# A change to a kernel

A Trainium2 kernel in raw Bass. Each change is traced through the code before it is run; then its result is given, and at the end why.

## The inputs

From the reference program:

~~~python
kernel_name = 'mk_macaron_d1_jaxref_r8_3c3bdf'
~~~

The reference program's inputs, by name, type and shape:

~~~text
L0_attn_x: float32 [1, 1024, 256]
L0_attn_Wq: float32 [256, 256]
L0_attn_bq: float32 [256]
L0_attn_Wk: float32 [256, 64]
L0_attn_bk: float32 [64]
L0_attn_Wv: float32 [256, 64]
L0_attn_bv: float32 [64]
L0_attn_Wo: float32 [256, 256]
L0_attn_bo: float32 [256]
L0_ffn_gate_w: float32 [16, 256]
L0_ffn_sgate_w: float32 [1, 256]
L0_ffn_w13: float32 [16, 352, 256]
L0_ffn_w2: float32 [16, 256, 176]
L0_ffn_shared_gate_up_w: float32 [1408, 256]
L0_ffn_shared_down_w: float32 [256, 704]
~~~

## The kernel

This version passes the check below. Parts that the changes do not touch are left out, as marked.

~~~python
import concourse.bass as bass
from concourse import mybir
from contextlib import ExitStack
F32, F16, BF16, I32 = mybir.dt.float32, mybir.dt.float16, mybir.dt.bfloat16, mybir.dt.int32
ALU, ACT, AX = mybir.AluOpType, mybir.ActivationFunctionType, mybir.AxisListType
P = 128
T, D = 1024, 256
TT = T // P
KC = D // P
NE, FE, FS = 16, 176, 704
TOPK = 4
FEXP = NE * FE
MX = FEXP // P
MT = -(-(FEXP + FS) // P)
FR = FEXP + FS - (MT - 1) * P
assert 2 * FR == P
NS = MT - MX
NX = T * 4 // P + NE - 1
FB = FE - P
WGU = 2 * KC * FE
WE_N = 2 * WGU + 4 * D
OFF_A, OFF_B = 2 * WGU, 2 * WGU + 2 * D
NST = 4
CAP = T + P
XR = D + NE + 16
PACK = 6
NG_E = 4
WC = 3 * D
NG = NE + 1
NC = 2
CH = T // NC
TPC = TT // NC
NP = TT // 2
NH, NKV, HD = 32, 8, 8
GQ = NH // NKV
QW, KW = NH * HD, NKV * HD
QKV = QW + 2 * KW
ROW = 32
GLO = P // ROW
GHI = NKV // GLO
EPS = 1e-5
WS = 64.0
NEG = -1.0e30
SCALE = HD ** -0.5
RING = 3
NA = 3
ORDER = (0, 1, 3, 4, 7, 6, 5, 2)
LEAN = {("m", 1): 0.25, ("st", 2): -0.5, ("f2b", 0): 0.25, ("q1", 2): -0.5, ("q1", 0): 1.0, ("f2b", 2): -0.5,
# ... lines 49 to 51 left out
UH = NH // GHI
AHEAD = 1
NROT = 4
LN_TILES = (TPC, 2)
LOW_POOL = (0, 1, 2, 3, 4, 5)
OUT_DVE = (3, 6)
LN_BASE = (0, 2, 6)
RINGED = ("pj", "kx", "q1", "m", "q2", "f1", "f2b", "f3")
def max_pieces(t):
    first, rest, out = min(t + 1, 4), max(t - 3, 0), []
    for h in range(0, NH, 4):
        out += [(i, 4 // first, 0, first) for i in range(h, h + 4, 4 // first)]
        if rest:
            out += [(i, 4 // rest, 4, rest) for i in range(h, h + 4, 4 // rest)]
    return out
def attention_schedule():
    PE, DVE, ACTE, POOL = range(4)
# ... lines 69 to 72 left out
    for i, t in enumerate(ORDER):
        streams[0].append(("q1", i))
        pieces = max_pieces(t)
        for n, piece in enumerate(pieces):
# ... lines 77 to 80 left out
            if (n + 1) % (len(pieces) // GHI) == 0:
# ... lines 82 to 85 left out
                else:
                    late.append(u)
    n, last = 0, None
    for i, t in enumerate(ORDER):
        for g in range(GHI):
# ... lines 91 to 158 left out
    def start(i, engine):
        e, j, cost, after, _ = queue[i][engine][at[i][engine]]
        begin = free[engine]
        if j:
            if (e, j - 1) not in ended:
                return None
            begin = max(begin, ended[e, j - 1] + 0.15)
        after = [a for a in after if a[1] >= 0]
        if j == 0 and e[0] in RINGED and len(ring) >= RING:
            after.append(ring[len(ring) - RING])
        for a in after:
            if a not in done:
                return None
            begin = max(begin, done[a])
        return begin
    while any(at[i][n] < len(queue[i][n]) for i in range(len(streams)) for n in range(4)):
        ready = []
        for i in range(len(streams)):
            for engine in range(4):
                if at[i][engine] < len(queue[i][engine]):
                    begin = start(i, engine)
                    if begin is not None:
                        lean = LEAN.get((queue[i][engine][at[i][engine]][0][0], engine), 0)
                        ready.append((begin - lean, i, engine, begin))
        _, i, engine, begin = min(ready)
        e, j, cost, _, final = queue[i][engine][at[i][engine]]
# ... lines 185 to 198 left out
def staging_jobs():
    jobs = [("S", s) for s in range(NS)]
    for g, pairs in enumerate(((0, 2, 4), (6, 8, 10), (12, 14, 16), (18, 20))):
        jobs += [("P", m) for m in pairs] + [("A", g), ("B", g)]
    return jobs + [("Q", k) for k in range(KC)] + [("V", 0)]
def expert_spans(m):
    f, out = m * P, []
    while f < (m + 1) * P:
        e, i = divmod(f, FE)
        n = min(FE - i, (m + 1) * P - f)
        out.append((e, i, f - m * P, n))
        f += n
    return out
def build(nc, x_in, w_in, gate_in, qkvo_in, bias_in, rope_in, ident_in, mask_in, out):
    ctx = ExitStack()
    with ctx:
        def sb(name, shape, dt):
            return ctx.enter_context(nc.sbuf_tensor(name, shape, dt))
        def sem(name):
            return ctx.enter_context(nc.semaphore(name))
        psum = ctx.enter_context(nc.psum_tensor("psum", [P, 8 * 512], F32))
        bank = [psum[:, 512 * i:512 * (i + 1)] for i in range(8)]
        xg_dram = nc.dram_tensor("xg_dram", (NE * CAP + P, XR), F32).ap()
        acc_dram = [[nc.dram_tensor(f"acc_dram{f}{a}", (T + P, D), F32).ap() for a in range(NA)] for f in range(2)]
# ... lines 223 to 237 left out
        xn = R1[:, 0:2048].rearrange("p (t d) -> p t d", t=TT)
        row_f = R1[:, 2048:2048 + TT * XR].rearrange("p (t n) -> p t n", t=TT)
        row_i = R1[:, 2048:2048 + TT * XR].bitcast(I32).rearrange("p (t n) -> p t n", t=TT)
        row_h = R1[:, 2048:2048 + TT * XR].bitcast(F16).rearrange("p (t n) -> p t n", t=TT)
        x_hl = row_h[:, :, 0:2 * D].rearrange("p t (a d) -> p t a d", a=2)
        cf = row_f[:, :, D:D + NE]
        token = row_i[:, :, D + NE:XR]
        v = R1[:, 0:2048].rearrange("p (s c n) -> p s c n", s=2, c=NC)
# ... lines 246 to 269 left out
        vals = sb("vals", [P, TT, NKV, 32], F32)
        early = vals[:, :, :, :].rearrange("p t g n -> p (t g n)")[:, 0:(TOPK - 1) * XR]
        early_f = early.rearrange("p (i n) -> p i n", n=XR)
        early_i = early.bitcast(I32).rearrange("p (i n) -> p i n", n=XR)
# ... lines 274 to 295 left out
        tab_p = o_tok[0:1, 128:144].bitcast(I32)
        o_hl = sb("o_hl", [P, 2, D], F16)
        oTT = sb("oTT", [P, 2, KC, P], F16)
        st = sb("st", [P, TT, 6], F32)
        mv = sb("mv", [P, TT, 2], F32)
        sd = sb("sd", [P, TT], F32)
        rs = sb("rs", [P, TT], F32)
        lg = sb("lg", [P, TT, NG], F32)
        mx = sb("mx", [P, TT], F32)
        ex = sb("ex", [P, TT, NG], F32)
        zeros2 = ex[:, :, :].rearrange("p t n -> p (t n)")[:, 0:P]
        den = sb("den", [P, TT, 2], F32)
        rden = sb("rden", [P, TT, 2], F32)
        pr = sb("pr", [P, TT, NE + TOPK], F32)
        top = sb("top", [P, TT, 8], F32)
        rest = sb("rest", [P, TT, NE + TOPK], F32)
        coef = sb("coef", [P, 4], F32)
        add_to = sb("add_to", [P, 8], I32)
        coef_of = sb("coef_of", [P, NE], F32)
        ones = sb("ones", [P, P], F16)
        below = sb("below", [P, P], F16)
        e_row = sb("e_row", [P, NE], F32)
        step128 = sb("step128", [P, TT], F32)
        index = sb("index", [P, NX + 1], F32)
        place = sb("place", [P, PACK], F32)
        s_x = [sem(f"s_x{t}") for t in range(TT)]
        s_const = sem("s_const")
        s_late = sem("s_late")
        s_w = [sem(f"s_w{i}") for i in range(NST)]
        s_dve = sem("s_dve")
        s_pool = sem("s_pool")
        s_iota = sem("s_iota")
        s_whi = sem("s_whi")
        s_wlo = sem("s_wlo")
        s_ghi = sem("s_ghi")
        s_glo = sem("s_glo")
        s_var = sem("s_var")
        s_sd = sem("s_sd")
        s_xn = sem("s_xn")
        s_xh = sem("s_xh")
        s_xl = [sem(f"s_xl{h}") for h in range(2)]
        s_xps = sem("s_xps")
        s_xT = sem("s_xT")
        s_xTd = sem("s_xTd")
        s_lg = sem("s_lg")
        s_d = sem("s_d")
        s_ex = sem("s_ex")
        s_sel = sem("s_sel")
        s_rank = sem("s_rank")
        s_rank_read = sem("s_rank_read")
        s_slot = sem("s_slot")
        s_tab = sem("s_tab")
        s_pad_src = sem("s_pad_src")
        s_tab_p = sem("s_tab_p")
        s_zero = [sem(f"s_zero{f}") for f in range(2)]
        s_token = sem("s_token")
        s_coef = sem("s_coef")
        s_scat = [sem(f"s_scat{i}") for i in range(TOPK)]
        s_pad = sem("s_pad")
        s_laid = sem("s_laid")
        s_gu = [sem(f"s_gu{c}") for c in range(NC)]
        s_sg = [sem(f"s_sg{c}") for c in range(NC)]
        s_v = [sem(f"s_v{c}") for c in range(NC)]
        s_hhi = [sem(f"s_hhi{c}") for c in range(NC)]
        s_hlo = [sem(f"s_hlo{c}") for c in range(NC)]
        s_y = [sem(f"s_y{c}") for c in range(NC)]
        s_shared = sem("s_shared")
        s_xg = [sem(f"s_xg{i}") for i in range(8)]
        s_xgp = sem("s_xgp")
        s_xgT = sem("s_xgT")
        s_gue = sem("s_gue")
        s_sge = sem("s_sge")
        s_he = sem("s_he")
        s_hhie = sem("s_hhie")
        s_hloe = sem("s_hloe")
        s_hp = sem("s_hp")
        s_hTe = sem("s_hTe")
        s_ye = sem("s_ye")
        s_ysb = sem("s_ysb")
        s_add = [sem(f"s_add{i}") for i in range(NA)]
        s_acc_first = [sem(f"s_acc_first{g}") for g in range(NP)]
        s_acc_next = [sem(f"s_acc_next{g}") for g in range(NP)]
        s_acc = [sem(f"s_acc{g}") for g in range(NP)]
        s_zero_src = sem("s_zero_src")
        s_w_zero = sem("s_w_zero")
        s_hagain = sem("s_hagain")
        s_comb = sem("s_comb")
        s_ident = sem("s_ident")
        s_out = sem("s_out")
        s_ready = sem("s_ready")
        s_swap = sem("s_swap")
        s_rot = sem("s_rot")
        s_qkhi = sem("s_qkhi")
        s_qklo = sem("s_qklo")
        s_fill = [sem(f"s_fill{i}") for i in range(RING)]
        s_free = [sem(f"s_free{i}") for i in range(RING)]
        s_m = sem("s_m")
        s_st = sem("s_st")
        s_exp = sem("s_exp")
        s_pv = sem("s_pv")
        s_oT = sem("s_oT")
        s_ohi = sem("s_ohi")
        s_olo = sem("s_olo")
        N_CONST, N_LATE = 2 * 16, 2 * 16
        jobs = staging_jobs()
        events, dve_events, act_events, pool_events = attention_schedule()
        values_done = sum(e[0] == "pv" for e in events)
        low_done = [2 * TPC + len(LOW_POOL), 2 * TPC + TT - len(LOW_POOL)]
        assert events[:2] == [("pj", 0), ("pj", 1)]
        turn = {e: n for n, e in enumerate(e for e in events if e[0] in RINGED)}
        last_m = {2 * e[2] + e[3][0] // UH: e for e in events if e[0] == "m"}
        ring_bank = [bank[4], bank[5], bank[7]]
        unit_end = {e[2]: e[1] + 1 for e in events if e[0] == "pv"}
        x_bank, gu_bank, h_bank, y_bank = bank[2:4], bank[0:2], bank[4:6], bank[6:8]
        def filled(eng, e):
            eng.wait_ge(s_fill[turn[e] % RING], turn[e] // RING + 1)
            return ring_bank[turn[e] % RING]
        def taken(eng, e):
            eng.wait_ge(s_free[turn[e] % RING], turn[e] // RING + 1)
        def lows_up_to(p):
            own = p in LOW_POOL
            return s_xl[0 if own else 1], 2 * TPC + sum((q in LOW_POOL) == own for q in range(p + 1))
        def transposed_out(eng, p):
            if p in OUT_DVE:
                eng.wait_ge(s_xTd, sum(q in OUT_DVE for q in range(p + 1)))
            else:
                eng.wait_ge(s_xT, 2 * TT + sum(q not in OUT_DVE for q in range(p + 1)))
        def free_of(e):
            return s_free[turn[e] % RING]
        def tile_rows(n, kind):
            s = n % NX
            rows, first = {F32: (row_f, early_f), F16: (row_h, early_h), I32: (row_i, early_i)}[kind]
            return first[:, s, :] if s < TOPK - 1 else rows[:, n % 8, :]
        def adds_up_to(n):
            return 16 * (n // NA + 1)
        def loads_up_to(j):
            return j // NST + 1
        def job_parts(j, part):
            kind, i = jobs[j]
            src = stage[:, j % NST, :]
            if kind == "S":
                return [(W_sh[:, part, i, :], src[:, 0:WC])]
            if kind == "Q":
                return [(qkvo_h[:, part, i, :], src[:, 0:QKV + D])]
            if kind == "V":
                return [(bias_h[0:1, part, :], src[0:1, 0:QKV + D])]
            if kind == "P":
                out = []
                for half in range(2):
                    tile = src[:, half * 2 * D:(half + 1) * 2 * D].rearrange("p (u k n) -> p k u n", u=2, k=KC)
                    for e, f, c, n in expert_spans(i + half):
                        to = W_ex[:, e, part * WGU:(part + 1) * WGU].rearrange("p (k u f) -> p k u f", k=KC, u=2)
                        out += [(to[:, k, :, f:f + n], tile[:, k, :, c:c + n]) for k in range(KC)]
                return out
            off = OFF_A if kind == "A" else OFF_B
            at = [(0, P)] if kind == "A" else [(64, FB)] if part else [(0, 64), (64, FB)]
            return [(W_ex[r:r + rows, NG_E * i:NG_E * (i + 1), off + part * D:off + (part + 1) * D],
                     src[0:rows].rearrange("p (e n) -> p e n", e=NG_E)) for r, rows in at]
        def jobs_of_position(s, c):
            counts = (1, 1, 1, 2, 2, 2, 2, 2, 2, 2, 2, 1)
            first = 1 + sum(counts[:2 * s + c])
            return range(first, first + counts[2 * s + c])
        job_of_tile = {1: 21, 3: 22, 5: 23, 7: 24, 13: 25, 15: 26, 16: 27}
        group_jobs = [max(j for j, job in enumerate(jobs) if job == ("B", g)) + 1 for g in range(NE // NG_E)]
        block = ctx.enter_context(nc.Block())
        w_rows = w_in.rearrange("m p n -> (m p) n")[:, 2 * D:3 * D]
        def load_job(eng, j):
            kind, i = jobs[j]
            to, done = stage[:, j % NST, :], s_w[j % NST]
            if kind == "S":
                eng.dma_start(to[:, 0:WC], w_in[MX + i]).then_inc(done, 16)
            elif kind == "Q":
                eng.dma_start(to[:, 0:QKV + D], qkvo_in[:, i, :]).then_inc(done, 16)
            elif kind == "V":
                eng.dma_start(to[0:1, 0:QKV + D], bias_in[0:1, :]).then_inc(done, 16)
            elif kind == "P":
                eng.dma_start(to.rearrange("p (m n) -> p m n", m=2),
                              w_in[i:i + 2, :, 0:2 * D].rearrange("m p n -> p m n")).then_inc(done, 16)
            else:
                rows = w_rows[NG_E * i * FE:NG_E * (i + 1) * FE, :].rearrange("(e f) n -> f e n", e=NG_E)
                to = to.rearrange("p (e n) -> p e n", e=NG_E)
                if kind == "A":
                    eng.dma_start(to, rows[0:P]).then_inc(done, 16)
                else:
                    eng.dma_start(to[0:FB], rows[P:FE]).then_inc(done, 16)
        @block.sync
        def _(sp):
            def load_tokens(f, s):
                n = f * NX + s
                if s == 0:
                    sp.wait_ge(s_tab, f + 1)
                    sp.wait_ge(s_pad, 16 * (NE + 1))
                if s < TOPK:
                    sp.wait_ge(s_scat[TOPK - 1 - s], 16 * TT * (f + 1))
                if n >= 8:
                    sp.wait_ge(s_xgp, n - 7)
                    sp.wait_ge(s_coef, n - 7)
                r = sp.value_load(tab_r[0:1, s:s + 1], min_val=0, max_val=NE * CAP)
                sp.dma_start(tile_rows(n, F32), xg_dram[bass.ds(r, P), :]).then_inc(s_xg[n % 8], 16)
            def fill_pads():
                sp.wait_ge(s_pad_src, 1)
                sp.dma_start(xg_dram[NE * CAP:NE * CAP + P, :], pad_f).then_inc(s_pad, 16)
                sp.wait_ge(s_tab_p, 1)
                for k in range(TOPK):
                    sp.wait_ge(s_scat[k], 16 * TT)
                for e in range(NE):
                    r = sp.value_load(tab_p[0:1, e:e + 1], min_val=0, max_val=NE * CAP - P)
                    sp.dma_start(xg_dram[bass.ds(r, P), :], pad_f).then_inc(s_pad, 16)
            def lay_pads(e):
                sp.dma_start(xg_dram[e * CAP:(e + 1) * CAP, :].rearrange("(j p) d -> p j d", p=P),
                             pad_f.unsqueeze(1).to_broadcast([P, CAP // P, XR])).then_inc(s_laid, 16)
            def clear_first(a):
                sp.dma_start(acc_dram[0][a].rearrange("(t p) d -> p t d", p=P),
                             zeros.unsqueeze(1).to_broadcast([P, TT + 1, D])).then_inc(s_zero[0], 16)
            def clear_second(i):
                a, half = i // 2, slice(i % 2 * P, (i % 2 + 1) * P)
                sp.dma_start(acc_dram[1][a][:, half].rearrange("(t p) d -> p t d", p=P),
                             zeros2.unsqueeze(1).to_broadcast([P, TT + 1, P])).then_inc(s_zero[1], 16)
            def load_sums(f):
                last = f * NX + NX - 1
                sp.wait_ge(s_ye, last + 1)
                for i, n in enumerate((last - 2, last - 1, last)):
                    sp.wait_ge(s_add[n % NA], adds_up_to(n))
                    done = (s_acc_first, s_acc_next, s_acc)[i]
                    for g in range(NP):
                        rows = acc_dram[f][n % NA][g * 2 * P:(g + 1) * 2 * P, :].rearrange("(t p) d -> p t d", p=P)
                        sp.dma_start(acc[(2, 0, 1)[i]][:, 2 * g:2 * g + 2, :], rows).then_inc(done[g], 16)
            xv = x_in.rearrange("(t p) d -> t p d", p=P)
            for t in range(TT):
                sp.dma_start(x_res[:, t, :], xv[t]).then_inc(s_x[t], 16)
                if t == TPC - 1:
                    sp.dma_start(ident[:], ident_in).then_inc(s_const, 16)
                    sp.dma_start(gate_f[:], gate_in).then_inc(s_const, 16)
                if t >= TT - 2:
                    load_job(sp, t - TT + 2)
            for j in range(2, NST):
                load_job(sp, j)
            sp.dma_start(maskf, mask_in).then_inc(s_late, 16)
            sp.dma_start(rope[:], rope_in).then_inc(s_late, 16)
            fill_pads()
            ov = out.rearrange("(t p) d -> p t d", p=P)
            for f in range(2):
                if f:
                    sp.wait_ge(s_zero_src, 1)
                    for e in range(NE):
                        sp.wait_ge(s_m, max(e, 1))
                        if e < 2 * NA:
                            clear_second(e)
                        lay_pads(e)
                for s in range(NX):
                    load_tokens(f, s)
                    if f == 0 and 3 <= s < 3 + NA:
                        clear_first(s - 3)
                load_sums(f)
            for g in range(NP):
                pair = slice(2 * g, 2 * g + 2)
                sp.wait_ge(s_comb, NP + g + 1)
                sp.dma_start(ov[:, pair, :], x_res[:, pair, :]).then_inc(s_out, 16)
            sp.wait_ge(s_out, 16 * NP)
        @block.gpsimd
        def _(pool):
            def constants():
                nc.gpsimd.iota(e_row[:], pattern=[[CAP, NE]], base=1, channel_multiplier=0,
                               allow_small_or_imprecise_dtypes=True)
                nc.gpsimd.iota(step128[:], pattern=[[P, TT]], base=0, channel_multiplier=0,
                               allow_small_or_imprecise_dtypes=True)
                nc.gpsimd.iota(index[:], pattern=[[1, NX + 1]], base=0, channel_multiplier=0,
                               allow_small_or_imprecise_dtypes=True)
                for j in range(PACK):
                    nc.gpsimd.memset(place[:, j:j + 1], float(NE ** j))
                nc.gpsimd.memset(ones[:], 1.0)
                nc.gpsimd.memset(zeros, 0.0).then_inc(s_pool, 1)
                pool.wait_ge(s_pool, 1)
                nc.gpsimd.affine_select(out=below[:], in_=ones[:], pattern=[[1, P]], compare_op=ALU.is_gt, fill=0.0,
                                        base=0, channel_multiplier=-1).then_inc(s_iota, 1)
            def attention_tiles(s):
                if s == 18:
                    pool.wait_ge(s_wlo, len(jobs))
                    nc.gpsimd.memset(kT[:, 0:NKV // 2, :].rearrange("p g n -> p (g n)").bitcast(F32), 0.0)
                elif s == 24:
                    nc.gpsimd.memset(kT[:, NKV // 2:NKV, :].rearrange("p g n -> p (g n)").bitcast(F32), 0.0)
                elif s == 28:
                    nc.gpsimd.memset(kaug[:], 0.0)
                    nc.gpsimd.memset(vals[:], 0.0).then_inc(s_pool, 1)
                elif s == 30:
                    nc.gpsimd.memset(zeros2, 0.0).then_inc(s_zero_src, 1)
                elif s == 32:
                    pool.wait_ge(s_pool, 2)
                    nc.gpsimd.memset(kaug[:, :, :, 24:26], 1.0)
                    nc.gpsimd.memset(vals[:, :, :, HD:HD + 1], 1.0).then_inc(s_ready, 1)
            def pad_rows():
                nc.gpsimd.memset(pad_f[:, 0:D + NE], 0.0)
                nc.gpsimd.iota(pad_f[:, D + NE:XR].bitcast(I32), pattern=[[0, XR - D - NE]], base=T,
                               channel_multiplier=1).then_inc(s_pad_src, 1)
            def token_numbers():
                nc.gpsimd.iota(token, pattern=[[P, TT], [0, XR - D - NE]], base=0,
                               channel_multiplier=1).then_inc(s_token, 1)
            def low_parts(r):
                for t in range(TPC):
                    if r == 1 and t == 2:
                        pool.wait_ge(s_comb, NP)
                        nc.gpsimd.memset(qaug[:, :, :, 24:32], 0.0).then_inc(s_ready, 1)
                    pool.wait_ge(s_xh, r * TT + t + 1)
                    nc.gpsimd.tensor_tensor(x_hl[:, t, 1, :], xn[:, t, :], x_hl[:, t, 0, :],
                                            ALU.subtract).then_inc(s_xl[0], 1)
            def scatter(f):
                pool.wait_ge(s_token, f + 1)
                pool.wait_ge(s_slot, f + 1)
                for h in range(2):
                    pool.wait_ge(s_xl[h], low_done[h] if f else TPC)
                if f:
                    pool.wait_ge(s_laid, 16 * NE)
                for k in reversed(range(TOPK)):
                    for t in range(TT):
                        nc.gpsimd.indirect_dma_start(
                            xg_dram, bass.IndirectOffsetOnAxis(ap=slot[:, t, k:k + 1], axis=0),
                            row_f[:, t, :], None).then_inc(s_scat[k], 16)
            def add_up(f, s):
                n = f * NX + s
                pool.wait_ge(s_ysb, n + 1)
                if s == 0:
                    pool.wait_ge(s_zero[f], 32 * NA if f else 16 * NA)
                if n >= NA:
                    pool.wait_ge(s_add[n % NA], adds_up_to(n - NA))
                nc.gpsimd.indirect_dma_start(
                    acc_dram[f][n % NA], bass.IndirectOffsetOnAxis(ap=add_to[:, n % 8:n % 8 + 1], axis=0),
                    y_sb[:, n % 4, :], None, compute_op=ALU.add).then_inc(s_add[n % NA], 16)
            constants()
            token_numbers()
            pad_rows()
            nc.gpsimd.memset(W_ex[:, :, OFF_B + D:WE_N].bitcast(F32), 0.0).then_inc(s_w_zero, 1)
            low_parts(0)
            scatter(0)
            for s in range(NX):
                add_up(0, s)
                attention_tiles(s)
            low_parts(1)
            for _, p in pool_events:
                pool.wait_ge(s_xh, 2 * TT + p + 1)
                nc.gpsimd.tensor_tensor(x_hl[:, ORDER[p], 1, :], xn[:, ORDER[p], :], x_hl[:, ORDER[p], 0, :],
                                        ALU.subtract).then_inc(s_xl[0], 1)
            token_numbers()
            scatter(1)
            for s in range(NX):
                add_up(1, s)
        @block.scalar
        def _(act):
            def weights_high(j):
                act.wait_ge(s_w[j % NST], 16 * loads_up_to(j))
                parts = job_parts(j, 0)
                for to, src in parts:
                    ins = nc.scalar.activation(to, src, ACT.Copy, scale=WS)
                ins.then_inc(s_whi, 1)
                if j >= 1 and j + NST - 1 < len(jobs):
                    act.wait_ge(s_wlo, j)
                    load_job(act, j + NST - 1)
            def layer_norm(r):
                def deviation(g):
                    act.wait_ge(s_var, LN_BASE[r] + g + 1)
                    part = slice(g * LN_TILES[r], (g + 1) * LN_TILES[r])
                    nc.scalar.activation(sd[:, part], mv[:, part, 1], ACT.Sqrt).then_inc(s_sd, 1)
                def high_part(t):
                    act.wait_ge(s_xn, r * TT + t + 1)
                    nc.scalar.activation(x_hl[:, t, 0, :], xn[:, t, :], ACT.Copy).then_inc(s_xh, 1)
                def evacuate(t):
                    act.wait_ge(s_xps, r * TT + t + 1)
                    ps = bank[t % 4][:, 0:256].bitcast(F16).rearrange("p (a k n) -> p a k n", a=2, k=KC)
                    nc.scalar.activation(xT[:, :, :, t * P:(t + 1) * P], ps, ACT.Copy).then_inc(s_xT, 1)
                deviation(0)
                for t in range(TPC):
                    high_part(t)
                    if r == 1 and t % 2:
                        deviation(t // 2 + 1)
                if r == 0:
# ... lines 670 to 680 left out
            def silu(f, s, c):
                n, rows = f * NS + s, FR if s == NS - 1 else P
                act.wait_ge(s_gu[c], n + 1)
                if n >= 1:
                    act.wait_ge(s_v[c], n)
                nc.scalar.activation(sg[0:rows, c, :], bank[c][0:rows, :], ACT.Silu,
                                     scale=1.0 / WS).then_inc(s_sg[c], 1)
            def high(f, s, c):
                n, rows = f * NS + s, FR if s == NS - 1 else P
                act.wait_ge(s_v[c], n + 1)
                if n >= 2:
                    act.wait_ge(s_y[c], n - 1)
                nc.scalar.activation(hT[0:rows, 0, s % 2, c * CH:(c + 1) * CH], v[0:rows, s % 2, c, :],
                                     ACT.Copy).then_inc(s_hhi[c], 1)
            def tokens_out(n):
                act.wait_ge(s_xgp, n + 1)
                if n >= 2:
                    act.wait_ge(s_gue, n - 1)
                nc.scalar.activation(xgT[:, n % 2, :], x_bank[n % 2][:, 0:256].bitcast(F16),
                                     ACT.Copy).then_inc(s_xgT, 1)
            def silu_expert(n):
                act.wait_ge(s_gue, n + 1)
                if n >= 2:
                    act.wait_ge(s_he, n - 1)
                nc.scalar.activation(sg_e[:, n % 2, :], gu_bank[n % 2][:, 0:FE], ACT.Silu,
                                     scale=1.0 / WS).then_inc(s_sge, 1)
            def high_expert(n):
                act.wait_ge(s_he, n + 1)
                if n >= 2:
                    act.wait_ge(s_hp, n - 1)
                nc.scalar.activation(h_hi[:, n % 2], h_e[:, n % 2, :], ACT.Copy).then_inc(s_hhie, 1)
                nc.scalar.activation(h_again[:, n % 2], h_e[:, n % 2, P:FE], ACT.Copy).then_inc(s_hagain, 1)
# ... lines 713 to 798 left out
        def _(dve):
            chain = [0]
            def link(ins):
                chain[0] += 1
                ins.then_inc(s_dve, 1)
                dve.wait_ge(s_dve, chain[0])
            def layer_norm(r):
                size = LN_TILES[r]
                def statistics(g):
# ... lines 808 to 818 left out
                    var = mv[:, g * size:(g + 1) * size, 1]
                    nc.vector.tensor_scalar(var, var, EPS, None, ALU.add).then_inc(s_var, 1)
                def normalise(t):
                    if t % size == 0:
                        g = t // size
                        dve.wait_ge(s_sd, LN_BASE[r] + g + 1)
                        part = slice(t, t + size)
                        link(nc.vector.reciprocal(rs[:, part], sd[:, part]))
                    nc.vector.tensor_scalar(xn[:, t, :], x_res[:, t, :], mv[:, t, 0:1], rs[:, t:t + 1],
                                            ALU.subtract, ALU.mult).then_inc(s_xn, 1)
                def low_part(t):
                    dve.wait_ge(s_xh, r * TT + t + 1)
                    nc.vector.tensor_tensor(x_hl[:, t, 1, :], xn[:, t, :], x_hl[:, t, 0, :],
                                            ALU.subtract).then_inc(s_xl[1], 1)
# ... lines 833 to 859 left out
            def router(f):
                dve.wait_ge(s_lg, f + 1)
                link(nc.vector.tensor_scalar(lg[:], bank[6][:, 0:TT * NG].rearrange("p (t e) -> p t e", t=TT),
                                             1.0 / WS, None, ALU.mult))
                link(nc.vector.tensor_reduce(mx[:], lg[:, :, 0:NE], axis=AX.X, op=ALU.max))
                nc.vector.tensor_tensor(lg[:, :, 0:NE], lg[:, :, 0:NE],
                                        mx[:, :].unsqueeze(2).to_broadcast([P, TT, NE]), ALU.subtract)
                nc.vector.tensor_scalar(lg[:, :, NE:NG], lg[:, :, NE:NG], -1.0, None, ALU.mult).then_inc(s_d, 1)
                nc.vector.memset(sel[:, TT, :], 0.0)
                dve.wait_ge(s_ex, f + 1)
                nc.vector.tensor_reduce(den[:, :, 0:1], ex[:, :, 0:NE], axis=AX.X, op=ALU.add)
                link(nc.vector.tensor_scalar(den[:, :, 1:2], ex[:, :, NE:NG], 1.0, None, ALU.add))
                link(nc.vector.reciprocal(rden[:], den[:]))
                link(nc.vector.tensor_tensor(pr[:, :, 0:NE], ex[:, :, 0:NE],
# ... lines 874 to 876 left out
                link(ins)
                link(nc.vector.memset(top[:, :, TOPK:8], -1.0))
                for t in range(TT):
                    ins = nc.vector.match_replace(out=rest[:, t, :], in_to_replace=top[:, t, :],
                                                  in_values=pr[:, t, :], imm_value=-1.0)
                link(ins)
                ins = nc.vector.tensor_scalar(sel[:, 0:TT, :], rest[:, :, 0:NE], 0.0, None, ALU.is_lt)
                ins.then_inc(s_sel, 1)
                dve.wait_ge(s_sel, f + 1)
                nc.vector.scalar_tensor_tensor(out=cf, in0=sel[:, 0:TT, :], scalar=0.5 / WS, in1=pr[:, :, 0:NE],
                                               op0=ALU.mult, op1=ALU.mult)
                link(nc.vector.tensor_scalar(rden[:, :, 1], rden[:, :, 1], 0.5 / WS, None, ALU.mult))
            def chosen(keys, offset):
                at = rank[:, 0:TT * NE].rearrange("p (t e) -> p t e", t=TT)
                link(nc.vector.tensor_tensor(keys, at, offset.unsqueeze(1).to_broadcast([P, TT, NE]), ALU.add))
                link(nc.vector.scalar_tensor_tensor(out=keys, in0=rest[:, :, 0:NE], scalar=0.0, in1=keys,
                                                    op0=ALU.is_lt, op1=ALU.mult))
            def slots(f):
                dve.wait_ge(s_rank, f + 1)
                ins = nc.vector.tensor_copy(rank, bank[7][:, 0:(TT + 1) * NE])
                ins.then_inc(s_rank_read, 1)
                dve.wait_ge(s_rank_read, f + 1)
                if f == 0:
                    dve.wait_ge(s_iota, 1)
                chosen(key, e_row[:])
                for t in range(TT):
                    ins = nc.vector.max(key8[:, t, :], key[:, t, :])
                link(ins)
                nc.vector.tensor_scalar(slot[:], key8[:, :, 0:TOPK], -1.0, None, ALU.add).then_inc(s_slot, 1)
            def tables(f, piece):
                count, nx = rank[:, TT * NE:(TT + 1) * NE], NX + 1
                numbers = index[:].unsqueeze(2).to_broadcast([P, nx, NE])
                if piece == 1:
                    link(nc.vector.tensor_scalar(tab_f[:, 3, 0:NE], e_row[0:1], -1.0, None, ALU.add))
                    if f == 0:
                        nc.vector.tensor_tensor(tab_p, tab_f[:, 3, 0:NE], count[0:1], ALU.add).then_inc(s_tab_p, 1)
                    link(nc.vector.tensor_tensor(over, count.unsqueeze(2).to_broadcast([P, NE, TT]),
                                                 step128[:].unsqueeze(1).to_broadcast([P, NE, TT]), ALU.is_gt))
                    link(nc.vector.tensor_reduce(tiles_e, over, axis=AX.X, op=ALU.add))
                    link(nc.vector.tensor_scalar(tiles_e, tiles_e, 1.0, None, ALU.max))
                    link(nc.vector.tensor_tensor_scan(ends, ones[:, 0:NE], tiles_e, 0.0, ALU.mult, ALU.add))
                    link(nc.vector.tensor_tensor(starts, ends, tiles_e, ALU.subtract))
# ... lines 919 to 927 left out
                else:
                    nc.vector.tensor_reduce(tab_f[:, 1, 0:nx], begun[0:1], axis=AX.X, op=ALU.add)
                    link(nc.vector.tensor_scalar(tab_f[:, 0, 0:nx], tab_f[:, 4, 0:nx], NE - 1.0, None, ALU.min))
                    numbers = tab_f[:, 0, 0:nx].rearrange("p (i j) -> p i j", j=PACK)
                    link(nc.vector.tensor_tensor(numbers, numbers, place[0:1].unsqueeze(1)
# ... lines 933 to 941 left out
            def weights_low(j):
                dve.wait_ge(s_whi, j + 1)
                for (to, src), (hi, _) in zip(job_parts(j, 1), job_parts(j, 0)):
                    if jobs[j][0] == "B":
                        hi = hi[0:FB]
                    ins = nc.vector.scalar_tensor_tensor(out=to, in0=src, scalar=WS, in1=hi, op0=ALU.mult,
                                                         op1=ALU.subtract)
                ins.then_inc(s_wlo, 1)
            def gated(f, s, c):
                n, rows = f * NS + s, FR if s == NS - 1 else P
                up = bank[c][FR:P, :] if s == NS - 1 else bank[2 + c][:, :]
                dve.wait_ge(s_sg[c], n + 1)
                if n >= 2:
                    dve.wait_ge(s_hhi[c], n - 1)
                nc.vector.scalar_tensor_tensor(out=v[0:rows, s % 2, c, :], in0=up, scalar=1.0 / WS,
                                               in1=sg[0:rows, c, :], op0=ALU.mult, op1=ALU.mult).then_inc(s_v[c], 1)
            def low(f, s, c):
                n, rows = f * NS + s, FR if s == NS - 1 else P
                dve.wait_ge(s_hhi[c], n + 1)
                nc.vector.tensor_tensor(hT[0:rows, 1, s % 2, c * CH:(c + 1) * CH], v[0:rows, s % 2, c, :],
                                        hT[0:rows, 0, s % 2, c * CH:(c + 1) * CH],
                                        ALU.subtract).then_inc(s_hlo[c], 1)
            def shared_out(f, t):
                dve.wait_ge(s_y[t // TPC], (f + 1) * NS)
                nc.vector.scalar_tensor_tensor(out=x_res[:, t, :], in0=bank[4 + t // 2][:, (t % 2) * D:(t % 2 + 1) * D],
                                               scalar=rden[:, t, 1:2], in1=x_res[:, t, :], op0=ALU.mult,
                                               op1=ALU.add).then_inc(s_shared, 1)
            def gated_expert(n):
                dve.wait_ge(s_sge, n + 1)
                if n >= 2:
                    dve.wait_ge(s_hagain, n - 1)
                nc.vector.scalar_tensor_tensor(out=h_e[:, n % 2, :], in0=gu_bank[n % 2][:, FE:2 * FE], scalar=1.0 / WS,
                                               in1=sg_e[:, n % 2, :], op0=ALU.mult, op1=ALU.mult).then_inc(s_he, 1)
            def hidden_out(n):
                dve.wait_ge(s_hp, n + 1)
                if n >= 2:
                    dve.wait_ge(s_ye, n - 1)
                nc.vector.tensor_copy(hTe[:, n % 2, :], h_bank[n % 2][:, 0:192].bitcast(F16)).then_inc(s_hTe, 1)
            def low_expert(n):
                dve.wait_ge(s_hhie, n + 1)
                nc.vector.tensor_tensor(h_lo[:, n % 2], h_e[:, n % 2, :], h_hi[:, n % 2],
                                        ALU.subtract).then_inc(s_hloe, 1)
            def coefficient(f, s):
                n = f * NX + s
                dve.wait_ge(s_xg[n % 8], 16 * (n // 8 + 1))
                if n >= 8:
                    dve.wait_ge(s_add[(n - 8) % NA], adds_up_to(n - 8))
                nc.vector.tensor_copy(add_to[:, n % 8:n % 8 + 1], tile_rows(n, I32)[:, D + NE:D + NE + 1])
                nc.vector.scalar_tensor_tensor(out=coef_of[:], in0=tile_rows(n, F32)[:, D:D + NE], scalar=1.0,
                                               in1=whose[:, s, :], op0=ALU.mult, op1=ALU.mult,
                                               accum_out=coef[:, n % 4:n % 4 + 1]).then_inc(s_coef, 1)
            def result_out(n):
                dve.wait_ge(s_ye, n + 1)
                dve.wait_ge(s_coef, n + 1)
                if n >= 4:
                    dve.wait_ge(s_add[(n - 4) % NA], adds_up_to(n - 4))
                nc.vector.tensor_scalar(y_sb[:, n % 4, :], y_bank[n % 2][:, 0:D], coef[:, n % 4:n % 4 + 1], None,
                                        ALU.mult).then_inc(s_ysb, 1)
            def add_first(f, g):
                pair = slice(2 * g, 2 * g + 2)
                dve.wait_ge(s_acc_first[g], 16 * (f + 1))
                link(nc.vector.tensor_tensor(x_res[:, pair, :], x_res[:, pair, :], acc[2][:, pair, :], ALU.add))
            def add_next(f, g):
                pair = slice(2 * g, 2 * g + 2)
                dve.wait_ge(s_acc_next[g], 16 * (f + 1))
                link(nc.vector.tensor_tensor(x_res[:, pair, :], x_res[:, pair, :], acc[0][:, pair, :], ALU.add))
            def combine(f, g):
                pair = slice(2 * g, 2 * g + 2)
                dve.wait_ge(s_acc[g], 16 * (f + 1))
                nc.vector.tensor_tensor(x_res[:, pair, :], x_res[:, pair, :], acc[1][:, pair, :],
                                        ALU.add).then_inc(s_comb, 1)
            def ffn(f):
# ... lines 1014 to 1049 left out
                for g in range(NP):
                    add_next(f, g)
            nc.vector.memset(pr[:, :, NE:NE + TOPK], -1.0)
            layer_norm(0)
            dve.wait_ge(s_w_zero, 1)
# ... lines 1055 to 1060 left out
            for e in dve_events:
                kind, t = e[0], e[1]
                if kind == "va":
# ... lines 1064 to 1072 left out
                    if t:
                        link(ins)
                        var = mv[:, :, 1] if t == 1 else mv[:, ORDER[-1]:ORDER[-1] + 1, 1]
                        nc.vector.tensor_scalar(var, var, EPS, None, ALU.add).then_inc(s_var, 1)
                elif kind == "sd":
                    dve.wait_ge(s_sd, LN_BASE[2] + t + 1)
# ... lines 1079 to 1094 left out
                elif kind == "pj":
# ... lines 1096 to 1114 left out
                    nc.vector.tensor_scalar(vals[:, t, :, 0:HD],
                                            ps[:, QW + KW:QKV].rearrange("p (h d) -> p h d", d=HD), 1.0 / WS, None,
                                            ALU.mult).then_inc(free_of(e), 1)
                    dve.wait_ge(s_swap, t + 1)
# ... lines 1119 to 1135 left out
                elif kind == "mx":
# ... lines 1137 to 1139 left out
                    if t >= 4:
# ... lines 1141 to 1143 left out
                        m_all = m_row[:]
                    link(nc.vector.tensor_scalar(qaug[:, t, h, 24], m_all, -1.0, None, ALU.mult))
                    nc.vector.scalar_tensor_tensor(out=qaug[:, t, h, 25], in0=m_all, scalar=-1.0,
                                                   in1=qaug[:, t, h, 24], op0=ALU.mult,
# ... lines 1148 to 1173 left out
        def _(pe):
            def split_product(o, stat, mov, k_parts, first=True, last=True, **kw):
                n = 0
                for k in range(k_parts):
                    for a, b in ((0, 0), (0, 1), (1, 0)):
                        ins = nc.tensor.matmul(o, stat(a, k), mov(b, k), start=first and n == 0,
                                               stop=last and n == 3 * k_parts - 1, **kw)
                        n += 1
                return ins
            def layer_norm(r, tiles=range(TT)):
                for t in tiles:
                    pe.wait_ge(s_xl[t // TPC], r * TPC + t % TPC + 1)
                    if t >= 4:
                        pe.wait_ge(s_xT, r * TT + t - 3)
                    ps = bank[t % 4][:, 0:256].bitcast(F16)
                    for a in range(2):
                        for k in range(KC):
                            q = a * KC + k
                            ins = nc.tensor.transpose(ps[:, q * P:(q + 1) * P],
                                                      x_hl[:, t, a, k * P:(k + 1) * P], ident16[:])
                    ins.then_inc(s_xps, 1)
            def gate_up(f, s, c):
                n = f * NS + s
                if f == 0:
                    pe.wait_ge(s_wlo, s + 1)
                if n >= 1:
                    pe.wait_ge(s_v[c], n)
                for u in range(1 if s == NS - 1 else 2):
                    ins = split_product(
                        bank[2 * u + c][:, :],
                        lambda a, k: W_sh[:, a, s, (2 * u + k) * P:(2 * u + k + 1) * P],
                        lambda b, k: xT[:, b, k, c * CH:(c + 1) * CH], KC)
                ins.then_inc(s_gu[c], 1)
            def down(f, s, c):
                rows = FR if s == NS - 1 else P
                pe.wait_ge(s_hlo[c], f * NS + s + 1)
                for t in range(c * TPC, (c + 1) * TPC):
                    o = bank[4 + t // 2][:, (t % 2) * D:(t % 2 + 1) * D]
                    ins = split_product(o, lambda a, k: hT[0:rows, a, s % 2, t * P:(t + 1) * P],
                                        lambda b, k: W_sh[0:rows, b, s, 2 * D:3 * D], 1,
                                        first=s == 0 and t % 2 == 0, last=s == NS - 1, skip_group_check=True)
                ins.then_inc(s_y[c], 1)
            def tokens(n):
                pe.wait_ge(s_xg[n % 8], 16 * (n // 8 + 1))
                if n >= 2:
                    pe.wait_ge(s_xgT, n - 1)
                ps = x_bank[n % 2][:, 0:256].bitcast(F16)
                for q in range(2 * KC):
                    ins = nc.tensor.transpose(ps[:, q * P:(q + 1) * P], tile_rows(n, F16)[:, q * P:(q + 1) * P],
                                              ident16[:])
                ins.then_inc(s_xgp, 1)
# ... lines 1225 to 1237 left out
            def hidden(n):
                pe.wait_ge(s_hloe, n + 1)
                pe.wait_ge(s_hagain, n + 1)
                if n >= 2:
                    pe.wait_ge(s_hTe, n - 1)
                ps = h_bank[n % 2][:, 0:192].bitcast(F16)
                nc.tensor.transpose(ps[:, 0:P], h_hi[:, n % 2, 0:P], ident16[:])
                nc.tensor.transpose(ps[:, P:2 * P], h_lo[:, n % 2, 0:P], ident16[:])
                ins = nc.tensor.transpose(ps[:, 2 * P:3 * P], h_rest[:, n % 2], ident16[:])
                ins.then_inc(s_hp, 1)
# ... lines 1248 to 1254 left out
                def rows(part, off, parts=P):
                    at = off + part * D
                    return W_ex[0:parts, bass.ds(e, 1), at:at + D].rearrange("p o n -> p (o n)")
# ... lines 1258 to 1264 left out
            def logits(t):
                return split_product(bank[6][:, t * NG:(t + 1) * NG],
                                     lambda a, k: xT[:, a, k, t * P:(t + 1) * P],
                                     lambda b, k: gate_h[:, b, k, :], KC)
            def ffn(f):
# ... lines 1270 to 1298 left out
                pe.wait_ge(s_tab, f + 1)
                expert, packed = {}, None
                for s in range(-1, NX + 2):
                    n = f * NX + s
# ... lines 1303 to 1322 left out
            def project(t, to):
                pe.wait_ge(s_xT, TT + t + 1)
                for part in range(2):
                    nc.tensor.matmul(to[:, 0:QKV], ones[0:1, :], bias_h[0:1, part, 0:QKV], start=part == 0, stop=False)
                return split_product(to[:, 0:QKV], lambda a, k: xT[:, a, k, t * P:(t + 1) * P],
                                     lambda b, k: qkvo_h[:, b, k, 0:QKV], KC, first=False)
# ... lines 1329 to 1452 left out
def kernel(L0_attn_x, L0_attn_Wq, L0_attn_bq, L0_attn_Wk, L0_attn_bk, L0_attn_Wv, L0_attn_bv, L0_attn_Wo,
           L0_attn_bo, L0_ffn_gate_w, L0_ffn_sgate_w, L0_ffn_w13, L0_ffn_w2, L0_ffn_shared_gate_up_w,
           L0_ffn_shared_down_w):
    import numpy as np
    import concourse.bacc as bacc
    from concourse.bass_utils import run_bass_kernel_spmd
    nc, arrays, shape = program_and_arrays(np, bacc, L0_attn_x, L0_attn_Wq, L0_attn_bq, L0_attn_Wk, L0_attn_bk,
                                           L0_attn_Wv, L0_attn_bv, L0_attn_Wo, L0_attn_bo, L0_ffn_gate_w,
                                           L0_ffn_sgate_w, L0_ffn_w13, L0_ffn_w2, L0_ffn_shared_gate_up_w,
                                           L0_ffn_shared_down_w)
    r = run_bass_kernel_spmd(nc, [arrays], core_ids=[0])
    return r.results[0]["out_dram"].reshape(shape)
def program_and_arrays(np, bacc, x, Wq, bq, Wk, bk, Wv, bv, Wo, bo, gate_w, sgate_w, w13, w2, sgu, sdn):
# ... lines 1466 to 1468 left out
    def lhs(rows):
        full = np.zeros((MT * P, D), f32)
        full[:len(rows)] = rows
        return full.reshape(MT, P, KC, P).transpose(0, 3, 2, 1).reshape(MT, P, D)
# ... lines 1473 to 1486 left out
    sign = np.tile(np.array([-1.0, 1.0], f32), HD // 2)
    rope = np.stack([np.cos(ang), np.sin(ang) * sign]).astype(f32).reshape(2, TT, P, HD).transpose(2, 0, 1, 3)
    ident = np.eye(P, dtype=f32)
    after = np.triu(np.full((P, P), NEG, f32), 1)
# ... lines 1491 to 1495 left out
    aps = [nc.dram_tensor(k, a.shape, F32, kind="ExternalInput").ap() for k, a in arrays.items()]
    out = nc.dram_tensor("out_dram", (T, D), F32, kind="ExternalOutput").ap()
# ... lines 1498 to 1500 left out
~~~

## The check

Each version is built for the chip and then run in the instruction-level simulator with its race detector on. The run must end, and the outputs must be finite and agree with the reference within bounds. A version can fail by a data race, a semaphore race, a deadlock, NaN or inf, wrong values, a read of memory that it has not written, or a refusal by the build. The simulator fills memory that was never written with NaN and refuses most reads of bytes that still belong to an earlier tile.

## Change 1, to the kernel above

~~~diff
--- before.py
+++ after.py
@@ -350,7 +350,7 @@
         s_zero = [sem(f"s_zero{f}") for f in range(2)]
         s_token = sem("s_token")
         s_coef = sem("s_coef")
-        s_scat = [sem(f"s_scat{i}") for i in range(TOPK)]
+        s_scat = [[sem(f"s_scat{i}_{b}") for b in range(2)] for i in range(TOPK)]
         s_pad = sem("s_pad")
         s_laid = sem("s_laid")
         s_gu = [sem(f"s_gu{c}") for c in range(NC)]
@@ -486,7 +486,8 @@
                     sp.wait_ge(s_tab, f + 1)
                     sp.wait_ge(s_pad, 16 * (NE + 1))
                 if s < TOPK:
-                    sp.wait_ge(s_scat[TOPK - 1 - s], 16 * TT * (f + 1))
+                    for b in range(2):
+                        sp.wait_ge(s_scat[TOPK - 1 - s][b], 8 * TT * (f + 1))
                 if n >= 8:
                     sp.wait_ge(s_xgp, n - 7)
                     sp.wait_ge(s_coef, n - 7)
@@ -497,7 +498,8 @@
                 sp.dma_start(xg_dram[NE * CAP:NE * CAP + P, :], pad_f).then_inc(s_pad, 16)
                 sp.wait_ge(s_tab_p, 1)
                 for k in range(TOPK):
-                    sp.wait_ge(s_scat[k], 16 * TT)
+                    for b in range(2):
+                        sp.wait_ge(s_scat[k][b], 8 * TT)
                 for e in range(NE):
                     r = sp.value_load(tab_p[0:1, e:e + 1], min_val=0, max_val=NE * CAP - P)
                     sp.dma_start(xg_dram[bass.ds(r, P), :], pad_f).then_inc(s_pad, 16)
@@ -607,9 +609,13 @@
                     pool.wait_ge(s_laid, 16 * NE)
                 for k in reversed(range(TOPK)):
                     for t in range(TT):
+                        if t >= 2:
+                            pool.wait_ge(s_scat[k][t % 2], 16 * (TT // 2 * f + t // 2))
+                        elif k < TOPK - 1:
+                            pool.wait_ge(s_scat[k + 1][t], 8 * TT * (f + 1))
                         nc.gpsimd.indirect_dma_start(
                             xg_dram, bass.IndirectOffsetOnAxis(ap=slot[:, t, k:k + 1], axis=0),
-                            row_f[:, t, :], None).then_inc(s_scat[k], 16)
+                            row_f[:, t, :], None).then_inc(s_scat[k][t % 2], 16)
             def add_up(f, s):
                 n = f * NX + s
                 pool.wait_ge(s_ysb, n + 1)
~~~

### Trace

1. The hunks in order.
 - Hunk 1: `s_scat` grows from 4 semaphores to a 4 by 2 table, `s_scat[k][b]`.
 - Hunk 2 (`load_tokens`): the wait at `16 * TT * (f + 1)` becomes two waits at `8 * TT * (f + 1)`.
 - Hunk 3 (`fill_pads`): for each k, two waits at `8 * TT` replace one at `16 * TT`.
 - Hunk 4 (`scatter`): Pool waits are added before the indirect DMA, and the increment goes to `s_scat[k][t % 2]`. No buffer, shape, offset or PSUM bank changes.

2. Does the semaphore count still fit? The printed list adds up as follows: 44 up to `s_coef`, 48 with the old `s_scat`, 50 with `s_pad` and `s_laid`, 62 with the six pairs `s_gu` to `s_y`, and 63 with `s_shared`. It then reaches 71 with `s_xg`, 82 through `s_ysb`, 85 with `s_add`, 97 with the three `s_acc` lists, and 121 at `s_olo`. The new total is 125. The Trainium skill's overview page gives 256 hardware semaphores per NeuronCore, so the four extra fit even with some reserved.

3. What are the final values per semaphore? TT = 8, so t in {0,2,4,6} increments `[k][0]` and t in {1,3,5,7} increments `[k][1]`. Each receives 4 DMAs times 16, which is 64 per feed-forward pass. The SP waits ask for 8·8·(f+1): 64 in pass 0 and 128 in pass 1. Both are reachable and both are the full count. `fill_pads` asks for 8·8 = 64 on all eight, which is all of pass 0. The old single wait at 128 covered the same eight DMAs, so nothing is lost.

4. Can the new Pool wait at `t >= 2` be off by one? The target is `16 * (TT // 2 * f + t // 2)`.
 - f=0, t=2: the target is 16 on `[k][0]`; only t=0 has been issued there, giving 16.
 - f=0, t=3: the target is 16 on `[k][1]`, from t=1.
 - f=0, t=5: the target is 32, from t=1 and t=3.
 - f=0, t=7: the target is 48, from t=1, 3 and 5.
 - f=1, t=2: the target is 16·5 = 80, which is 64 from pass 0 plus 16 from t=0.
 - f=1, t=7: the target is 16·7 = 112, which is 64 + 48.
 Each target equals exactly what was issued earlier on that semaphore. It is reachable, and it means that no DMA remains in flight on it when the next is issued.

5. And the `elif` for t in {0, 1}? The loop runs k = 3, 2, 1, 0. For k=3, `k < TOPK - 1` is false, so there is no wait. For k=2, t=0 the wait is `s_scat[3][0]` at 64(f+1), whose four DMAs were all issued in the preceding inner loop. For k=2, t=1 it is `s_scat[3][1]` at the same value. k=1 and k=0 look at k=2 and k=1, issued before them. The index k+1 never exceeds 3 and t is 0 or 1, so nothing leaves the table. No wait looks forward, so Pool cannot block on a DMA it has yet to issue.

6. Can two in-flight DMAs on one semaphore satisfy a partial wait? The Trainium skill's DMA page warns that a shared semaphore's partial count can be filled by a later DMA's early engines. Here an intermediate target such as 32 is awaited while only two 16s have been issued, and the third goes out after the wait. Two DMAs are in flight at most, one per parity, on different semaphores. At a change of k they are also on different semaphores. The partial counts are unambiguous.

7. Could a pass 1 increment meet a pass 0 wait on SP? The first such increment is f=1, k=3, t=0 on `s_scat[3][0]`. It is issued after Pool has finished `add_up(0, NX-1)`, which waits on `s_ysb`. That needs `s_ye`, `tokens` and `s_xg`, hence SP's loads of pass 0. SP passed the `fill_pads` waits and its s < 4 waits before those loads. So every pass 0 wait is behind, including those on `s_scat[0][0]` and `s_scat[0][1]`, whose last pass 0 DMAs Pool itself never waits for.

8. Does the added blocking of Pool close a cycle? While it waits in `scatter(0)`, the DMAs complete on their own once issued. `s_tab_p` and `s_tab` come from DVE, whose printed inputs to them do not use later Pool work. SP's `fill_pads` waits for the scatters and not the reverse. In pass 1 `s_laid` was already required before the first scatter, and SP issues those pads before its `load_tokens(1, ...)` waits. The new waits therefore only delay.

9. Do the DRAM accesses keep their order? In pass 1, the load of tile s=0 waits for k=3 only, while k=2 to 0 may still write. `nc.vector.max` gives keys in descending order, and the key grows with expert number, so expert 0 can occupy only k=3 and expert 1 only k=3 or k=2. Tile s belongs to an expert no greater than s, as `tiles_e` is at least 1. The waits, cumulative over s = 0, 1, 2, 3, cover k = 3, 2, 1, 0 with both parities. The scatter rows stay distinct, and fewer now overlap.

10. Are the scatter sources held until read? `row_f` is reused by token tiles from s=3. By then SP has waited for all eight semaphores at the pass's full value, so all 32 source reads are done. `slot` is rewritten by DVE in pass 1, behind the same chain of loads. The early tiles for s < 3 live in `vals`, which the scatter does not touch.

11. Does any other line use `s_scat`? The printed SP and Pool uses are all converted. Parts of `ffn`, `tables` and `work` are left out, so whether one uses the list directly is not shown; no printed line suggests it.

12. Forecast: the riskiest new access is the intermediate Pool wait on a semaphore carrying several scatters. It is closed by `pool.wait_ge(s_scat[k][t % 2], 16 * (TT // 2 * f + t // 2))`, whose target matches every DMA issued before it. Final counts, indices and the semaphore total also agree. A pass is expected.

Verdict before the run: it passes the check (chance of passing: 94 in 100).

### Result

The version passed the check. It also gave the right result on a Trainium2 chip.

## Why change 1 passed

A near version failed with a semaphore race:

~~~text
SemaphoreRace: Pool (I-1921) waits for semaphore $147 s_scat3 >= 16, which can be met by Pool (I-1915) (incremented it to 16) and also by Pool (I-1918) (incremented it to 32): on hardware the wait may pass after either.
~~~

From that version to this one:

~~~diff
--- before.py
+++ after.py
@@ -351,5 +351,5 @@
         s_token = sem("s_token")
         s_coef = sem("s_coef")
-        s_scat = [sem(f"s_scat{i}") for i in range(TOPK)]
+        s_scat = [[sem(f"s_scat{i}_{b}") for b in range(2)] for i in range(TOPK)]
         s_pad = sem("s_pad")
         s_laid = sem("s_laid")
@@ -487,5 +487,6 @@
                     sp.wait_ge(s_pad, 16 * (NE + 1))
                 if s < TOPK:
-                    sp.wait_ge(s_scat[TOPK - 1 - s], 16 * TT * (f + 1))
+                    for b in range(2):
+                        sp.wait_ge(s_scat[TOPK - 1 - s][b], 8 * TT * (f + 1))
                 if n >= 8:
                     sp.wait_ge(s_xgp, n - 7)
@@ -498,5 +499,6 @@
                 sp.wait_ge(s_tab_p, 1)
                 for k in range(TOPK):
-                    sp.wait_ge(s_scat[k], 16 * TT)
+                    for b in range(2):
+                        sp.wait_ge(s_scat[k][b], 8 * TT)
                 for e in range(NE):
                     r = sp.value_load(tab_p[0:1, e:e + 1], min_val=0, max_val=NE * CAP - P)
@@ -609,10 +611,10 @@
                     for t in range(TT):
                         if t >= 2:
-                            pool.wait_ge(s_scat[k], 16 * (TT * f + t - 1))
+                            pool.wait_ge(s_scat[k][t % 2], 16 * (TT // 2 * f + t // 2))
                         elif k < TOPK - 1:
-                            pool.wait_ge(s_scat[k + 1], 16 * (TT * f + TT - 1 + t))
+                            pool.wait_ge(s_scat[k + 1][t], 8 * TT * (f + 1))
                         nc.gpsimd.indirect_dma_start(
                             xg_dram, bass.IndirectOffsetOnAxis(ap=slot[:, t, k:k + 1], axis=0),
-                            row_f[:, t, :], None).then_inc(s_scat[k], 16)
+                            row_f[:, t, :], None).then_inc(s_scat[k][t % 2], 16)
             def add_up(f, s):
                 n = f * NX + s
~~~

The riskiest place is Pool's mid-stream wait, which throttles the scatters while later ones are already issued. The near version kept one semaphore per k and waited `16 * (TT * f + t - 1)`. At f=0, k=3, t=2 that is 16, with t=0 and t=1 both issued and each adding 16. The message says `s_scat3 >= 16` can be met by either of I-1915 and I-1918. These are likely the t=0 and t=1 scatters, with I-1921 the t=2 scatter.

Here the increments go to `s_scat[k][t % 2]`. The wait `16 * (TT // 2 * f + t // 2)` equals everything issued on that semaphore so far: 16 at t=2 or 3, 32 at t=5, 48 at t=7. At a change of k, `s_scat[k + 1][t]` is awaited at its pass total, 64(f+1). Pool keeps at most two scatters in flight, one per semaphore, so no wait has two candidate increments.

The rule that a wait must not be open to an uncounted increment ordered neither after the wait nor after the increments it counts comes from the check and the message. The Trainium skill's page "DMA: Bandwidth & Descriptors" gives the hardware ground: DMAs in flight that share a semaphore can fill a count with partial completions.

The trace in hindsight. The forecast was right. Step 6 decided it, using step 4's targets (16, 16, 32, 48, 80, 112) and step 5's change of k; these recount correctly. So does step 2's total: 121 semaphores before and 125 now.

One side remark in step 7 is false: "whose last pass 0 DMAs Pool itself never waits for". In pass 1, at k=0 and t=2, Pool waits for `s_scat[0][0]` at 80, which includes all 64 of pass 0, as step 4 itself computes; t=3 does the same for `s_scat[0][1]`. It is true only within pass 0, where Pool's last target is 48. The ordering argument through SP stands.

Step 11's doubt about unseen uses of `s_scat`, and the left-out DVE lines behind step 8, are settled for this check by the simulator pass; the chip result was reported separately.

To carry over. When a queue of DMAs is throttled by waiting for an older one while newer ones are in flight, check that each wait's target equals all increments issued so far on that semaphore, or that any it leaves out are ordered after those it counts, including across the loop's changes of k and pass.
